# A change to a kernel

A Trainium2 kernel in raw Bass. Each change is traced through the code before it is run; then its result is given, and at the end why.

## The inputs

The reference program's inputs, by name, type and shape:

~~~text
dense_ctx: float32 [512, 16]
ids: int32 [512, 32]
tbl_0: float32 [1250, 32]
tbl_1: float32 [12500, 32]
tbl_2: float32 [125000, 32]
tbl_3: float32 [12500, 32]
tbl_4: float32 [125000, 32]
tbl_5: float32 [12500, 32]
tbl_6: float32 [12500, 32]
tbl_7: float32 [1000, 32]
tbl_8: float32 [1000, 32]
tbl_9: float32 [12500, 32]
tbl_10: float32 [1000, 32]
tbl_11: float32 [125000, 32]
tbl_12: float32 [125000, 32]
tbl_13: float32 [12500, 32]
tbl_14: float32 [125000, 32]
tbl_15: float32 [125000, 32]
tbl_16: float32 [1000, 32]
tbl_17: float32 [1000, 32]
tbl_18: float32 [12500, 32]
tbl_19: float32 [1000, 32]
tbl_20: float32 [125000, 32]
tbl_21: float32 [1250, 32]
tbl_22: float32 [1000, 32]
tbl_23: float32 [1000, 32]
tbl_24: float32 [1250, 32]
tbl_25: float32 [1250, 32]
tbl_26: float32 [1250, 32]
tbl_27: float32 [1250, 32]
tbl_28: float32 [1000, 32]
tbl_29: float32 [1250, 32]
tbl_30: float32 [1250, 32]
tbl_31: float32 [1000, 32]
W_top1: float32 [272, 512]
b_top1: float32 [512]
W_top2: float32 [512, 256]
b_top2: float32 [256]
W_top3: float32 [256, 1]
L0_rec_filter_0: float32 [1, 1024, 128]
L0_rec_filter_1: float32 [1, 4096, 128]
~~~

## The kernel

This version passes the check below. Lines that stand in the diff are not repeated here, as marked.

~~~python
from contextlib import ExitStack
import numpy as np
import concourse.bass as bass
from concourse import mybir
BATCH, FIELDS, DIM, MAPS = 512, 32, 32, 128
DENSE, HID1, HID2 = 16, 512, 256
P = 128
TILES = BATCH // P
D_GROUP = 4
GROUPS_TILE = DIM // D_GROUP
GROUPS = TILES * GROUPS_TILE
CHUNKS = GROUPS * D_GROUP
SHIFTS = FIELDS // 2
TAIL = FIELDS // 2
KQ = SHIFTS * FIELDS // P
# ... lines 16 to 23 stand in the diff
ACT_N, DVE_N = D_GROUP * ACT_C, D_GROUP * DVE_C
ACT_RING, DVE_RING, PROD_RING = 2, 4, 2 * ACT_C
# ... lines 26 to 42 stand in the diff
        def sb(name, shape, dt=f32):
            return ctx.enter_context(nc.sbuf_tensor("sb_" + name, shape, dt))
        def sem(name):
            return ctx.enter_context(nc.semaphore(name))
        ids_sb = sb("ids", [P, TILES, FIELDS], i32)
        ids_next = sb("ids_next", [P, FIELDS], i32)
        rows_next = sb("rows_next", [P, FIELDS, DIM])
# ... lines 50 to 61 stand in the diff
        w0t_b = sb("w0t_b", [P, MAPS])
        w0t_hi = sb("w0t_hi", [P, MAPS], f32r)
        w0t_r = sb("w0t_r", [P, MAPS], f32r)
        ident = sb("ident", [P, P])
        ident_r = sb("ident_r", [P, P], f32r)
        c1_hi = sb("c1_hi", [P, 2, D_GROUP * P], f32r)
        c1_lo = sb("c1_lo", [P, 2, D_GROUP * P], f32r)
        w1_raw = sb("w1_raw", [P, FIELDS, MAPS])
        w1_hi = sb("w1_hi", [P, FIELDS * MAPS], f32r)
        w1_lo = sb("w1_lo", [P, FIELDS * MAPS], f32r)
        prod = sb("prod", [P, PROD_RING, BANK])
        gpair = sb("gpair", [P, 2 * BANK])
        gsum = sb("gsum", [P, D_GROUP, BANK])
        gfold = sb("gfold", [P, D_GROUP, BANK // 2])
        acc = sb("acc", [P, 2, D_GROUP, 2 * MAPS])
        c2 = sb("c2", [P, D_GROUP, MAPS])
        s1 = sb("s1", [P, TILES, D_GROUP * P])
        s2 = sb("s2", [P, TILES, D_GROUP * MAPS])
        wt1 = sb("wt1", [P, 2, HID1])
        wt1_d = sb("wt1_d", [DENSE, HID1])
        wt2 = sb("wt2", [P, HID1 // P, HID2])
        wt3 = sb("wt3", [P, HID2 // P])
        bt1 = sb("bt1", [P, HID1 // P])
        bt2 = sb("bt2", [P, HID2 // P])
        dense_sb = sb("dense", [P, TILES, DENSE])
        dense_t = sb("dense_t", [DENSE, BATCH])
        f1 = sb("f1", [P, BATCH])
        f2b = sb("f2b", [P, TILES, MAPS])
        f2 = sb("f2", [P, BATCH])
        s_half = sb("s_half", [P, 2, TILES, 2 * P])
        h1 = sb("h1", [P, HID1 // P, BATCH])
        h2 = sb("h2", [P, HID2 // P, BATCH])
        y_sb = sb("y", [1, BATCH])
        banks = [ctx.enter_context(nc.psum_tensor(f"bank{i}", [P, BANK], f32)) for i in range(8)]
# ... lines 96 to 115 stand in the diff
            sp.dma_start(ids_sb[:, :, :], ids.rearrange("(t p) f -> p t f", p=P)).then_inc(ids_in, 16)
            sp.dma_start(w1_raw[:, :, :], w1.rearrange("(h m) n -> m h n", m=MAPS)).then_inc(w1_in, 16)
            sp.dma_start(wt1[:, :, :], w_top1[0:2 * P, :].rearrange("(k p) n -> p k n", p=P)).then_inc(mlp_in, 16)
            sp.dma_start(wt1_d[:, :], w_top1[2 * P:2 * P + DENSE, :]).then_inc(mlp_in, 16)
            sp.dma_start(wt2[:, :, :], w_top2.rearrange("(k p) n -> p k n", p=P)).then_inc(mlp_in, 16)
            sp.dma_start(wt3[:, :], w_top3.rearrange("(k p) o -> p (k o)", p=P),
                         allow_slow_non_contiguous=True).then_inc(mlp_in, 16)
            sp.dma_start(bt1[:, :], b_top1.rearrange("(k p) -> p k", p=P),
                         allow_slow_non_contiguous=True).then_inc(mlp_in, 16)
# ... lines 125 to 130 stand in the diff
        @block.gpsimd
        def _(pool):
            def wait(semaphore, value):
                if not isinstance(value, int) or value > 0:
                    pool.wait_ge(semaphore, value)
            def settle():
                pool.sem_inc(settled, 1)
            def gather(src_ids, f):
                nc.gpsimd.indirect_dma_start(
                    out=rows_next[:, f, :], out_offset=None, in_=tables[f],
                    in_offset=bass.IndirectOffsetOnAxis(ap=src_ids, axis=0)).then_inc(gathered[f // F_BLOCK], 16)
            def switch_tile(t):
                for block_sem in gathered:
                    pool.wait_ge(block_sem, 16 * F_BLOCK * (t + 1))
                pool.wait_ge(xs_ready, GROUPS_TILE * t)
                pool.wait_ge(row_steps, ROW_STEPS * GROUPS_TILE * t)
                settle()
                nc.gpsimd.tensor_copy(emb[:, :, :], rows_next[:, :, :].rearrange("p f d -> p d f")).then_inc(emb_ready, 1)
                pool.wait_ge(emb_ready, t)
# ... lines 150 to 170 stand in the diff
            def add_products(g, c):
                wait(sums, SUM_N * g + 2 * c)
                if c == 0:
                    wait(folded, g)
                pool.wait_ge(products, ACT_N * g + ACT_C * (c + 1))
                both = prod[:, (c % 2) * ACT_C:(c % 2 + 1) * ACT_C, :].rearrange("p k n -> p (k n)")
                nc.gpsimd.tensor_tensor(out=gpair[:, :], in0=both[:, 0:2 * BANK], in1=both[:, 2 * BANK:4 * BANK],
                                        op=ALU.add).then_inc(sums, 1)
                pool.wait_ge(sums, SUM_N * g + 2 * c + 1)
                nc.gpsimd.tensor_tensor(out=gsum[:, c, :], in0=gpair[:, 0:BANK], in1=gpair[:, BANK:2 * BANK],
                                        op=ALU.add).then_inc(sums, 1)
            def fold(g):
                pool.wait_ge(sums, SUM_N * (g + 1))
                wait(final_steps, 3 * g)
                nc.gpsimd.tensor_tensor(out=gfold[:, :, :], in0=gsum[:, :, 0:BANK // 2], in1=gsum[:, :, BANK // 2:BANK],
                                        op=ALU.add).then_inc(folded, 1)
            nc.gpsimd.memset(ident[:, :], 0.0).then_inc(ident_steps, 1)
            pool.wait_ge(ident_steps, 1)
            nc.gpsimd.affine_select(out=ident[:, :], in_=ident[:, :], compare_op=ALU.not_equal, fill=1.0, base=0,
                                    pattern=[[-1, P]], channel_multiplier=1).then_inc(ident_steps, 1)
            pool.wait_ge(ids_in, 16)
            for f in range(FIELDS):
                gather(ids_sb[:, 0, f:f + 1], f)
            pool.wait_ge(emb_first, BLOCKS)
            stage_rows(0, 0, 0)
            stage_scalars(0, 0)
            stage_rows(1, 1, D_GROUP)
            def batch_tile(t, last):
                for j in range(GROUPS_TILE):
                    g = GROUPS_TILE * t + j
                    for c in range(D_GROUP):
                        q = D_GROUP * j + c
                        if not last:
                            if q == 0:
# ... lines 205 to 222 stand in the diff
            batch_tile(0, False)
            with pool.Fori(1, TILES - 1) as t:
                batch_tile(t, False)
# ... lines 226 to 256 stand in the diff
                    hi, lo = (x[:, parity, c * P:(c + 1) * P] for x in (c1_hi, c1_lo))
# ... lines 258 to 266 stand in the diff
                            k = ACT_C * c + ACT_BANKS.index(hq)
                            if not (first and k < ACT_RING):
                                pe.wait_ge(products, ACT_N * g + k + 1 - ACT_RING)
                            bank, full = ps_act[k % ACT_RING], act_full
                        else:
                            k = DVE_C * c + DVE_BANKS.index(hq)
                            if not (first and k < DVE_RING):
                                pe.wait_ge(stt_done, STT_N * g + H_BANK * (k + 1 - DVE_RING))
                            bank, full = ps_dve[k % DVE_RING], dve_full
                        cols = slice(hq * BANK, (hq + 1) * BANK)
                        nc.tensor.matmul(bank[:, :], hi, w1_hi[:, cols], start=True, stop=False)
                        nc.tensor.matmul(bank[:, :], hi, w1_lo[:, cols], start=False, stop=False)
                        nc.tensor.matmul(bank[:, :], lo, w1_hi[:, cols], start=False, stop=True).then_inc(full, 1)
            def turn_features(tiles):
                part = mlp_part(tiles)
                if part == 0:
                    pe.wait_ge(mlp_in, 16 * MLP_DMAS)
                else:
                    pe.wait_ge(h2_ready, HID2 // P)
                for i, t in enumerate(range(tiles.start, tiles.stop)):
                    last = nc.tensor.transpose(ps_turn[0:DENSE, i * P:(i + 1) * P], dense_sb[:, t, :], ident[:, :])
                last.then_inc(mlp_turned, 1)
                pe.wait_ge(mlp_fold, 4 * (part + 1))
                for i, t in enumerate(range(tiles.start, tiles.stop)):
                    last = nc.tensor.transpose(ps_c1[:, i * P:(i + 1) * P], f2b[:, t, :], ident[:, :])
                last.then_inc(mlp_turned, 1)
            def mlp(tiles):
                part, cols = mlp_part(tiles), slice(tiles.start * P, tiles.stop * P)
                n = cols.stop - cols.start
                pe.wait_ge(mlp_copied, 2 * (part + 1))
                for m in range(HID1 // P):
                    if m == 2:
                        pe.wait_ge(products, ACT_N * GROUPS)
                    if m == 2 and part:
                        pe.wait_ge(y_ready, part)
                    maps, bank = slice(m * P, (m + 1) * P), banks[m]
                    nc.tensor.matmul(bank[:, 0:n], wt1[:, 0, maps], f1[:, cols], start=True, stop=False)
                    nc.tensor.matmul(bank[:, 0:n], wt1[:, 1, maps], f2[:, cols], start=False, stop=False)
                    nc.tensor.matmul(bank[:, 0:n], wt1_d[:, maps], dense_t[:, cols], start=False, stop=True).then_inc(h1_full, 1)
                for m in range(HID2 // P):
                    for k in range(HID1 // P):
                        if m == 0:
                            pe.wait_ge(h1_ready, HID1 // P * part + max(k, 1) + 1)
                        last = nc.tensor.matmul(banks[m][:, 0:n], wt2[:, k, m * P:(m + 1) * P], h1[:, k, cols],
                                                start=k == 0, stop=k == HID1 // P - 1)
                    last.then_inc(h2_full, 1)
                for k in range(HID2 // P):
                    pe.wait_ge(h2_ready, HID2 // P * part + k + 1)
                    last = nc.tensor.matmul(banks[2][0:1, 0:n], wt3[:, k:k + 1], h2[:, k, cols], start=k == 0, stop=k == HID2 // P - 1)
# ... lines 316 to 365 stand in the diff
                            continue
                        i = ACT_BANKS.index(hq)
                        k = ACT_C * c + i
                        if i == 0 and (c >= 2 or not first):
                            act.wait_ge(sums, SUM_N * g + 2 * (c - 2) + 1)
                        act.wait_ge(act_full, ACT_N * g + k + 1)
                        for j in range(H_BANK):
                            h = hq * H_BANK + j
                            cols = slice(j * MAPS, (j + 1) * MAPS)
                            last_product = nc.scalar.activation(prod[:, k % PROD_RING, cols], ps_act[k % ACT_RING][:, cols],
                                                                ACT.Copy, scale=xs[:, parity, c, h:h + 1])
                        last_product.then_inc(products, 1)
            def copy_features(tiles):
                part, cols = mlp_part(tiles), slice(tiles.start * P, tiles.stop * P)
                n = cols.stop - cols.start
                act.wait_ge(mlp_turned, 2 * part + 1)
# ... lines 382 to 394 stand in the diff
                part, cols = mlp_part(tiles), slice(tiles.start * P, tiles.stop * P)
                n = cols.stop - cols.start
                if part:
                    copy_features(tiles)
                for m in range(HID1 // P):
                    act.wait_ge(h1_full, HID1 // P * part + m + 1)
                    nc.scalar.activation(h1[:, m, cols], banks[m][:, 0:n], ACT.Relu, bias=bt1[:, m:m + 1]).then_inc(h1_ready, 1)
                for m in range(HID2 // P):
                    act.wait_ge(h2_full, HID2 // P * part + m + 1)
                    nc.scalar.activation(h2[:, m, cols], banks[m][:, 0:n], ACT.Relu, bias=bt2[:, m:m + 1]).then_inc(h2_ready, 1)
                act.wait_ge(y_full, part + 1)
# ... lines 406 to 419 stand in the diff
            dve.wait_ge(w0_steps, 2)
            nc.vector.tensor_tensor(out=w0m[:, :, :], in0=w0m[:, :, :], in1=w0m_b[:, :, :], op=ALU.add)
# ... lines 422 to 429 stand in the diff
            for i in range(BLOCKS):
                fields = slice(i * F_BLOCK, (i + 1) * F_BLOCK)
                dve.wait_ge(gathered[i], 16 * F_BLOCK)
# ... lines 433 to 442 stand in the diff
                nc.vector.scalar_tensor_tensor(out=c1_lo[:, parity, :], in0=ps_c1[:, :], scalar=0.0,
                                               in1=c1_hi[:, parity, :].bitcast(f32), op0=ALU.max,
                                               op1=ALU.subtract).then_inc(lo_ready, 1)
                dve.wait_ge(c1_free, n)
                nc.vector.scalar_tensor_tensor(out=s1[:, tile, :], in0=ps_c1[:, :], scalar=0.0, in1=s1[:, tile, :],
                                               op0=ALU.max, op1=ALU.add).then_inc(c1_free, 1)
            def finish(n, parity, tile, step):
                if step == 0:
                    dve.wait_ge(folded, n + 1)
                    nc.vector.tensor_tensor(out=acc[:, parity, :, :], in0=acc[:, parity, :, :], in1=gfold[:, :, :],
                                            op=ALU.add).then_inc(final_steps, 1)
                elif step == 1:
                    dve.wait_ge(final_steps, 3 * n + 1)
                    nc.vector.tensor_tensor(out=c2[:, :, :], in0=acc[:, parity, :, 0:MAPS],
                                            in1=acc[:, parity, :, MAPS:2 * MAPS], op=ALU.add).then_inc(final_steps, 1)
                else:
                    dve.wait_ge(final_steps, 3 * n + 2)
                    nc.vector.scalar_tensor_tensor(out=s2[:, tile, :], in0=c2[:, :, :].rearrange("p d n -> p (d n)"),
                                                   scalar=0.0, in1=s2[:, tile, :], op0=ALU.max,
                                                   op1=ALU.add).then_inc(final_steps, 1)
            def group(g, parity, tile_next, tile_before, first=False, last=False):
                dve.wait_ge(xs_ready, g + 1)
                for c in range(D_GROUP):
                    if c == D_GROUP - 1 and not first:
# ... lines 467 to 474 stand in the diff
                            fold_features(EARLY)
                        if hq in ACT_BANKS:
                            continue
                        k = DVE_C * c + DVE_BANKS.index(hq)
                        if c == 1 and not first and k > DVE_C:
                            finish(g - 1, 1 - parity, tile_before, k - DVE_C - 1)
                        dve.wait_ge(dve_full, DVE_N * g + k + 1)
                        bank = ps_dve[k % DVE_RING]
                        for j in range(H_BANK):
                            h = hq * H_BANK + j
                            half = acc[:, parity, c, (i % 2) * MAPS:(i % 2 + 1) * MAPS]
                            source = bank[:, j * MAPS:(j + 1) * MAPS]
                            x_h = xs[:, parity, c, h:h + 1]
                            if i < 2:
                                ins = nc.vector.tensor_scalar(half, source, x_h, None, ALU.mult)
                            else:
                                dve.wait_ge(stt_done, STT_N * g + H_BANK * k + j - 1)
                                ins = nc.vector.scalar_tensor_tensor(out=half, in0=source, scalar=x_h, in1=half,
                                                                     op0=ALU.mult, op1=ALU.add)
                            ins.then_inc(stt_done, 1)
                            i += 1
            def fold_features(tiles):
                part = mlp_part(tiles)
                f1_t = f1[:, :].rearrange("p (t b) -> p t b", t=TILES)
                for m, (src, dst) in enumerate(((s2, f2b[:, tiles, :]), (s1, f1_t[:, tiles, :]))):
                    nc.vector.tensor_tensor(out=s_half[:, m, tiles, :], in0=src[:, tiles, 0:2 * P],
                                            in1=src[:, tiles, 2 * P:4 * P], op=ALU.add).then_inc(mlp_fold, 1)
                    dve.wait_ge(mlp_fold, 4 * part + 2 * m + 1)
                    nc.vector.tensor_tensor(out=dst, in0=s_half[:, m, tiles, 0:P], in1=s_half[:, m, tiles, P:2 * P],
                                            op=ALU.add).then_inc(mlp_fold, 1)
            dve.wait_ge(sums_zeroed, 2)
            for kq in range(KQ):
                make_pairs(0, kq)
            low_part(0, 0, 0)
            group(0, 0, 0, 0, first=True)
            with dve.Fori(0, (GROUPS - 2) // 2) as i:
                group(2 * i + 1, 1, (i + 1) // 4, i // 4)
                group(2 * i + 2, 0, (2 * i + 3) // 8, (2 * i + 1) // 8)
            group(GROUPS - 1, 1, None, TILES - 1, last=True)
            dve.wait_ge(stt_done, STT_N * GROUPS)
            for step in range(3):
                finish(GROUPS - 1, 1, TILES - 1, step)
            dve.wait_ge(final_steps, 3 * GROUPS)
            fold_features(LATE)
def kernel(**inputs):
    import concourse.bacc as bacc
    from concourse.bass_utils import run_bass_kernel_spmd
    nc = bacc.Bacc("TRN2", target_bir_lowering=False, num_devices=1)
    h, k = np.arange(FIELDS)[None, :], np.arange(SHIFTS + 1)[:, None]
# ... lines 524 to 546 stand in the diff
~~~

## The check

Each version is built for the chip and then run in the instruction-level simulator with its race detector on. The run must end, and the outputs must be finite and agree with the reference within bounds. A version can fail by a data race, a semaphore race, a deadlock, NaN or inf, wrong values, a read of memory that it has not written, or a refusal by the build. The simulator fills memory that was never written with NaN and refuses most reads of bytes that still belong to an earlier tile.

## Change 1, to the kernel above

~~~diff
--- before.py
+++ after.py
@@ -16,8 +16,7 @@
 BANK = 512
 H_BANK = BANK // MAPS
 HQ = FIELDS // H_BANK
-LOW_ROW = 3 * FIELDS
-TAIL_ROW = 2 * FIELDS
+TAIL_ROWS = 4 * TAIL
 ACT_BANKS = (0, 2, 4, 6)
 DVE_BANKS = tuple(hq for hq in range(HQ) if hq not in ACT_BANKS)
 ACT_C, DVE_C = len(ACT_BANKS), len(DVE_BANKS)
@@ -26,17 +25,20 @@
 STT_N = DVE_N * H_BANK
 SUM_N = 2 * D_GROUP
 assert ACT_C == 4 and ACT_N % ACT_RING == 0 and DVE_N % DVE_RING == 0 and ACT_N % PROD_RING == 0
-TURN_AT = {(0, 0): 0, (0, 3): 1, (0, 6): 2, (1, 3): 3, (1, 7): 4, (2, 3): 5}
-USES = 2 + KQ
+TURN_AT = (2, 4)
+EVACUATE_AT = (2, 5)
+PAIRS_AT = {(0, 3): 0, (0, 5): 1, (0, 7): 2, (1, 3): 3}
+LOADS = 2 * (P // FIELDS)
 L1_AT = {(1, 1): 0, (1, 5): 1, (2, 1): 2, (2, 5): 3, (2, 7): 4}
 HIGH_AT, LOW_AT = (3, 0), (3, 1)
 BLOCKS = 4
 F_BLOCK = FIELDS // BLOCKS
+GATHER_CHUNKS = 22
 EARLY = slice(0, TILES - 1)
 LATE = slice(TILES - 1, TILES)
 def mlp_part(tiles):
     return 0 if tiles == EARLY else 1
-def cin_tower(nc, dense, ids, tables, w_top1, b_top1, w_top2, b_top2, w_top3, w0_a, w0_b, select, w1, out):
+def cin_tower(nc, dense, ids, tables, w_top1, b_top1, w_top2, b_top2, w_top3, w0_a, w0_b, w1, out):
     f32, f32r, i32 = mybir.dt.float32, mybir.dt.float32r, mybir.dt.int32
     ALU, ACT = mybir.AluOpType, mybir.ActivationFunctionType
     with ExitStack() as ctx:
@@ -50,12 +52,12 @@
         emb = sb("emb", [P, DIM, FIELDS])
         xs = sb("xs", [P, 2, D_GROUP, FIELDS])
         tail_raw = sb("tail_raw", [P, D_GROUP, TAIL])
-        rows = sb("rows", [P, 2, D_GROUP, P], f32r)
-        rows_t = sb("rows_t", [P, D_GROUP * P], f32r)
+        tails = sb("tails", [P, 2, D_GROUP * TAIL_ROWS], f32r)
+        tails_t = sb("tails_t", [P, 2 * P], f32r)
+        x_rows = sb("x_rows", [P, 2, P])
+        x_t = sb("x_t", [P, P])
         x_own = sb("x_own", [P, D_GROUP * P])
         pairs = sb("pairs", [P, KQ, D_GROUP * P])
-        select_raw = sb("select_raw", [P, 1 + KQ, P])
-        select_r = sb("select_r", [P, 1 + KQ, P], f32r)
         w0m = sb("w0m", [P, KQ, MAPS])
         w0m_b = sb("w0m_b", [P, KQ, MAPS])
         w0t = sb("w0t", [P, MAPS])
@@ -96,20 +98,22 @@
         ps_turn, ps_c1 = banks[0], banks[1]
         ps_act, ps_dve = banks[2:2 + ACT_RING], banks[2 + ACT_RING:]
         ids_in, w0_in, w1_in, mlp_in = map(sem, ("ids_in", "w0_in", "w1_in", "mlp_in"))
-        w0_zeroed, sums_zeroed, select_in = map(sem, ("w0_zeroed", "sums_zeroed", "select_in"))
+        sums_zeroed = sem("sums_zeroed")
         ids_staged, emb_first, emb_ready, settled = map(sem, ("ids_staged", "emb_first", "emb_ready", "settled"))
         gathered = [sem(f"gathered_{i}") for i in range(BLOCKS)]
         ident_steps, ident_ready, w0_steps, w1_hi_ready, w1_lo_ready = map(sem, ("ident_steps", "ident_ready", "w0_steps", "w1_hi_ready", "w1_lo_ready"))
-        xs_ready, row_steps, pairs_ready, select_ready = map(sem, ("xs_ready", "row_steps", "pairs_ready", "select_ready"))
+        xs_ready, row_steps, pairs_ready, tail_used = map(sem, ("xs_ready", "row_steps", "pairs_ready", "tail_used"))
         turned, evacuated, l1_done = map(sem, ("turned", "evacuated", "l1_done"))
+        written, spread = map(sem, ("written", "spread"))
         hi_ready, lo_ready, c1_free = map(sem, ("hi_ready", "lo_ready", "c1_free"))
         act_full, dve_full, products, stt_done = map(sem, ("act_full", "dve_full", "products", "stt_done"))
         sums, folded, final_steps = map(sem, ("sums", "folded", "final_steps"))
         mlp_fold, mlp_turned, mlp_copied = map(sem, ("mlp_fold", "mlp_turned", "mlp_copied"))
         h1_full, h1_ready, h2_full, h2_ready = map(sem, ("h1_full", "h1_ready", "h2_full", "h2_ready"))
         y_full, y_ready, stored = map(sem, ("y_full", "y_ready", "stored"))
-        ROW_STEPS = 5
-        W0_DMAS, MLP_DMAS = 10, 7
+        ROW_STEPS = 4
+        W0_DMAS, MLP_DMAS = 4, 7
+        turned_x = nc.dram_tensor("turned_x", (2, 2 * FIELDS, D_GROUP * P), f32).ap()
         block = ctx.enter_context(nc.Block())
         @block.sync
         def _(sp):
@@ -125,6 +129,29 @@
             sp.dma_start(bt2[:, :], b_top2.rearrange("(k p) -> p k", p=P),
                          allow_slow_non_contiguous=True).then_inc(mlp_in, 16)
             sp.dma_start(dense_sb[:, :, :], dense.rearrange("(t p) f -> p t f", p=P)).then_inc(mlp_in, 16)
+            def spread_rows(n, parity):
+                slot, row = turned_x[parity], D_GROUP * P
+                sp.wait_ge(evacuated, 2 * n + 1)
+                if not isinstance(n, int) or n >= 2:
+                    sp.wait_ge(spread, 16 * LOADS * (n - 1))
+                for half in range(2):
+                    dst = bass.AP(slot.tensor, slot.offset + half * FIELDS * row, [[P, D_GROUP], [row, FIELDS], [1, P]])
+                    sp.dma_start(dst, x_t[:, :]).then_inc(written, 16)
+                sp.wait_ge(written, 32 * (n + 1))
+                if not isinstance(n, int) or n >= 1:
+                    sp.wait_ge(pairs_ready, KQ * n)
+                for a in range(P // FIELDS):
+                    sp.dma_start(x_own[a * FIELDS:(a + 1) * FIELDS, :], slot[0:FIELDS, :]).then_inc(spread, 16)
+                if not isinstance(n, int) or n >= 1:
+                    sp.wait_ge(l1_done, n)
+                for a in range(P // FIELDS):
+                    src = bass.AP(slot.tensor, slot.offset + a * row, [[row, FIELDS], [P // FIELDS * row, KQ], [1, row]])
+                    sp.dma_start(pairs[a * FIELDS:(a + 1) * FIELDS, :, :], src).then_inc(spread, 16)
+            spread_rows(0, 0)
+            spread_rows(1, 1)
+            with sp.Fori(1, GROUPS // 2) as i:
+                spread_rows(2 * i, 0)
+                spread_rows(2 * i + 1, 1)
             sp.wait_ge(y_ready, 2)
             sp.dma_start(out.rearrange("b o -> o b"), y_sb[:, :]).then_inc(stored, 16)
             sp.wait_ge(stored, 16)
@@ -150,21 +177,17 @@
                 settle()
             def stage_rows(n, parity, d0):
                 x = emb[:, d0:d0 + D_GROUP, :]
-                x_hi = rows[:, parity, :, 0:FIELDS]
-                spread = lambda ap: ap.unsqueeze(2).to_broadcast([P, D_GROUP, 2, TAIL])
-                x_a, x_b = spread(x[:, :, 0:TAIL]), spread(x[:, :, TAIL:2 * TAIL])
-                slots = rows[:, parity, :, TAIL_ROW:P].rearrange("p d (a s h) -> p d a s h", a=2, s=2)
+                twice = lambda ap: ap.unsqueeze(2).to_broadcast([P, D_GROUP, 2, TAIL])
+                x_a, x_b = twice(x[:, :, 0:TAIL]), twice(x[:, :, TAIL:2 * TAIL])
+                slots = tails[:, parity, :].rearrange("p (d a s h) -> p d a s h", d=D_GROUP, a=2, s=2)
                 wait(row_steps, ROW_STEPS * n)
                 settle()
-                nc.gpsimd.tensor_copy(x_hi, x).then_inc(row_steps, 1)
+                nc.gpsimd.tensor_copy(x_rows[:, parity, :].rearrange("p (d f) -> p d f", d=D_GROUP), x).then_inc(row_steps, 1)
                 nc.gpsimd.tensor_tensor(out=tail_raw[:, :, :], in0=x[:, :, 0:TAIL], in1=x[:, :, TAIL:2 * TAIL],
                                         op=ALU.mult).then_inc(row_steps, 1)
                 nc.gpsimd.tensor_tensor(out=slots[:, :, :, 0, :], in0=x_a, in1=x_b, op=ALU.mult).then_inc(row_steps, 1)
-                pool.wait_ge(row_steps, ROW_STEPS * n + 1)
-                nc.gpsimd.tensor_tensor(out=rows[:, parity, :, FIELDS:2 * FIELDS], in0=x, in1=x_hi.bitcast(f32),
-                                        op=ALU.subtract).then_inc(row_steps, 1)
                 pool.wait_ge(row_steps, ROW_STEPS * n + 3)
-                nc.gpsimd.tensor_tensor(out=slots[:, :, :, 1, :], in0=spread(tail_raw[:, :, :]),
+                nc.gpsimd.tensor_tensor(out=slots[:, :, :, 1, :], in0=twice(tail_raw[:, :, :]),
                                         in1=slots[:, :, :, 0, :].bitcast(f32), op=ALU.subtract).then_inc(row_steps, 1)
             def stage_scalars(d0, parity):
                 nc.gpsimd.tensor_copy(xs[:, parity, :, :], emb[:, d0:d0 + D_GROUP, 0:FIELDS]).then_inc(xs_ready, 1)
@@ -205,18 +228,18 @@
                                 nc.gpsimd.tensor_copy(ids_next[:, :], ids_sb[:, t + 1, :]).then_inc(ids_staged, 1)
                                 pool.wait_ge(ids_staged, t + 1)
                                 settle()
-                            if q < 24:
-                                for f in range(q * FIELDS // 24, (q + 1) * FIELDS // 24):
+                            if q < GATHER_CHUNKS:
+                                for f in range(q * FIELDS // GATHER_CHUNKS, (q + 1) * FIELDS // GATHER_CHUNKS):
                                     gather(ids_next[:, f:f + 1], f)
                         if c == 1 and not (last and j == GROUPS_TILE - 1):
                             wait(products, ACT_N * g)
                             wait(stt_done, STT_N * g)
                             settle()
                             stage_scalars(D_GROUP * ((j + 1) % GROUPS_TILE), (j + 1) % 2)
-                        if c == 2 and not (last and j >= GROUPS_TILE - 2):
+                        if c == 1 and not (last and j >= GROUPS_TILE - 2):
                             if j == GROUPS_TILE - 2:
                                 switch_tile(t + 1)
-                            pool.wait_ge(turned, USES * g + 1)
+                            pool.wait_ge(turned, g + 1)
                             stage_rows(g + 2, j % 2, D_GROUP * ((j + 2) % GROUPS_TILE))
                         add_products(g, c)
                     fold(g)
@@ -226,31 +249,32 @@
             batch_tile(TILES - 1, True)
         @block.tensor
         def _(pe):
-            def turn(n, parity, u):
-                if u == 0:
-                    pe.wait_ge(pairs_ready, KQ * n)
-                    pe.wait_ge(row_steps, ROW_STEPS * (n + 1))
-                    for d in range(D_GROUP):
-                        last = nc.tensor.transpose(ps_turn[:, d * P:(d + 1) * P].bitcast(f32r), rows[:, parity, d, :], ident_r[:, :])
-                else:
-                    if u <= 2:
-                        pe.wait_ge(evacuated, 2 * n + u)
-                    else:
-                        pe.wait_ge(pairs_ready, KQ * n + u - 2)
-                    last = nc.tensor.matmul(ps_turn[:, :], select_r[:, u - 1, :], rows_t[:, :], start=True, stop=True)
+            def turn(n, parity):
+                pe.wait_ge(row_steps, ROW_STEPS * (n + 1))
+                if not isinstance(n, int) or n >= 1:
+                    pe.wait_ge(evacuated, 2 * n)
+                nc.tensor.transpose(ps_turn[:, 0:P], x_rows[:, parity, :], ident[:, :])
+                for j in range(2):
+                    last = nc.tensor.transpose(ps_turn[:, (j + 1) * P:(j + 2) * P].bitcast(f32r),
+                                               tails[:, parity, j * P:(j + 1) * P], ident_r[:, :])
                 last.then_inc(turned, 1)
             def layer1(n, step):
                 if step == 0:
-                    pe.wait_ge(evacuated, 2 * n + 1)
-                    pe.wait_ge(c1_free, n)
-                    nc.tensor.matmul(ps_c1[:, :], w0t_r[:, :], rows_t[:, :], start=True, stop=False)
+                    pe.wait_ge(evacuated, 2 * n + 2)
+                    if not isinstance(n, int) or n >= 1:
+                        pe.wait_ge(c1_free, n)
+                    by_parity = ps_c1[:, :].rearrange("p (j s b) -> p s j b", s=2, b=P)
+                    for s in range(2):
+                        rows = slice(s * TAIL_ROWS, (s + 1) * TAIL_ROWS)
+                        last = nc.tensor.matmul(by_parity[:, s], w0t_r[rows, :], tails_t[rows, :], start=True, stop=False)
+                    last.then_inc(tail_used, 1)
                 else:
                     kq = step - 1
                     pe.wait_ge(pairs_ready, KQ * n + step)
                     last = nc.tensor.matmul(ps_c1[:, :], w0m[:, kq, :], pairs[:, kq, :], start=False, stop=step == KQ)
                     if step == KQ:
                         last.then_inc(l1_done, 1)
-            def group(g, parity, first=False, last=False):
+            def group(g, parity, first=False, before_last=False, last=False):
                 pe.wait_ge(hi_ready, g + 1)
                 pe.wait_ge(lo_ready, g + 1)
                 for c in range(D_GROUP):
@@ -258,9 +282,9 @@
                     for hq in range(HQ):
                         if last and (c, hq) == (3, 0):
                             turn_features(EARLY)
+                        if (c, hq) == TURN_AT and not (last or before_last):
+                            turn(g + 2, parity)
                         if not last:
-                            if (c, hq) in TURN_AT:
-                                turn(g + 1, 1 - parity, TURN_AT[c, hq])
                             if (c, hq) in L1_AT:
                                 layer1(g + 1, L1_AT[c, hq])
                         if hq in ACT_BANKS:
@@ -316,50 +340,51 @@
                 last.then_inc(y_full, 1)
             pe.wait_ge(ident_steps, 2)
             pe.wait_ge(ident_ready, 1)
-            pe.wait_ge(select_ready, 1)
-            for u in range(USES):
-                turn(0, 0, u)
-            pe.wait_ge(w0_steps, 4)
+            turn(0, 0)
+            turn(1, 1)
+            pe.wait_ge(w0_steps, 5)
             for step in range(KQ + 1):
                 layer1(0, step)
             pe.wait_ge(w1_hi_ready, 1)
             pe.wait_ge(w1_lo_ready, 1)
             group(0, 0, first=True)
-            with pe.Fori(0, (GROUPS - 2) // 2) as i:
+            with pe.Fori(0, (GROUPS - 2) // 2 - 1) as i:
                 group(2 * i + 1, 1)
                 group(2 * i + 2, 0)
+            group(GROUPS - 3, 1)
+            group(GROUPS - 2, 0, before_last=True)
             group(GROUPS - 1, 1, last=True)
             mlp(EARLY)
             turn_features(LATE)
             mlp(LATE)
         @block.scalar
         def _(act):
-            act.dma_start(select_raw[:, :, :], select.rearrange("s p m -> p s m")).then_inc(select_in, 16)
             for src, dst in (w0_a, w0m), (w0_b, w0m_b):
                 act.dma_start(dst[:, :, :], src[0:KQ * P, :].rearrange("(k p) n -> p k n", p=P)).then_inc(w0_in, 16)
-            act.wait_ge(w0_zeroed, 2)
             for src, dst in (w0_a, w0t), (w0_b, w0t_b):
-                for row in range(TAIL_ROW, P, TAIL):
-                    act.dma_start(dst[row:row + TAIL, :], src[KQ * P:KQ * P + TAIL, :]).then_inc(w0_in, 16)
+                repeated = bass.AP(src.tensor, src.offset + KQ * P * MAPS, [[0, P // TAIL], [MAPS, TAIL], [1, MAPS]])
+                act.dma_start(dst[:, :], repeated).then_inc(w0_in, 16)
             act.wait_ge(w1_in, 16)
             nc.scalar.activation(w1_hi[:, :], w1_raw[:, :, :].rearrange("p h n -> p (h n)"), ACT.Copy).then_inc(w1_hi_ready, 1)
-            def evacuate(n, u):
-                if u == 0:
-                    act.wait_ge(l1_done, n)
-                else:
-                    act.wait_ge(pairs_ready, KQ * n)
-                act.wait_ge(turned, USES * n + u + 1)
-                nc.scalar.activation((x_own if u else rows_t)[:, :], ps_turn[:, :], ACT.Copy).then_inc(evacuated, 1)
+            def evacuate(n):
+                later = not isinstance(n, int) or n >= 1
+                act.wait_ge(turned, n + 1)
+                if later:
+                    act.wait_ge(written, 32 * n)
+                nc.scalar.activation(x_t[:, :], ps_turn[:, 0:P], ACT.Copy).then_inc(evacuated, 1)
+                if later:
+                    act.wait_ge(tail_used, n)
+                nc.scalar.activation(tails_t[:, :], ps_turn[:, P:3 * P], ACT.Copy).then_inc(evacuated, 1)
             def high_part(n, parity):
                 act.wait_ge(l1_done, n + 1)
                 nc.scalar.activation(c1_hi[:, parity, :], ps_c1[:, :], ACT.Relu).then_inc(hi_ready, 1)
-            def group(g, parity, first=False, last=False):
+            def group(g, parity, first=False, before_last=False, last=False):
                 act.wait_ge(xs_ready, g + 1)
                 for c in range(D_GROUP):
                     for hq in range(HQ):
+                        if (c, hq) == EVACUATE_AT and not (last or before_last):
+                            evacuate(g + 2)
                         if not last:
-                            if TURN_AT.get((c, hq), 2) < 2:
-                                evacuate(g + 1, TURN_AT[c, hq])
                             if (c, hq) == HIGH_AT:
                                 high_part(g + 1, 1 - parity)
                         if hq not in ACT_BANKS:
@@ -382,13 +407,15 @@
                 nc.scalar.activation(dense_t[:, cols], ps_turn[0:DENSE, 0:n], ACT.Copy).then_inc(mlp_copied, 1)
                 act.wait_ge(mlp_turned, 2 * part + 2)
                 nc.scalar.activation(f2[:, cols], ps_c1[:, 0:n], ACT.Copy).then_inc(mlp_copied, 1)
-            for u in range(2):
-                evacuate(0, u)
+            evacuate(0)
             high_part(0, 0)
+            evacuate(1)
             group(0, 0, first=True)
-            with act.Fori(0, (GROUPS - 2) // 2) as i:
+            with act.Fori(0, (GROUPS - 2) // 2 - 1) as i:
                 group(2 * i + 1, 1)
                 group(2 * i + 2, 0)
+            group(GROUPS - 3, 1)
+            group(GROUPS - 2, 0, before_last=True)
             group(GROUPS - 1, 1, last=True)
             copy_features(EARLY)
             for tiles in (EARLY, LATE):
@@ -406,14 +433,10 @@
                 nc.scalar.activation(y_sb[:, cols], banks[2][0:1, 0:n], ACT.Copy).then_inc(y_ready, 1)
         @block.vector
         def _(dve):
-            nc.vector.memset(w0t[:, :], 0.0).then_inc(w0_zeroed, 1)
-            nc.vector.memset(w0t_b[:, :], 0.0).then_inc(w0_zeroed, 1)
             nc.vector.memset(s1[:, :, :], 0.0).then_inc(sums_zeroed, 1)
             nc.vector.memset(s2[:, :, :], 0.0).then_inc(sums_zeroed, 1)
             dve.wait_ge(ident_steps, 2)
             nc.vector.tensor_copy(ident_r[:, :], ident[:, :]).then_inc(ident_ready, 1)
-            dve.wait_ge(select_in, 16)
-            nc.vector.tensor_copy(select_r[:, :, :], select_raw[:, :, :]).then_inc(select_ready, 1)
             dve.wait_ge(w0_in, 16 * W0_DMAS)
             nc.vector.memset(w0m_b[0:FIELDS, 0, :], 0.0).then_inc(w0_steps, 1)
             nc.vector.tensor_tensor(out=w0t[:, :], in0=w0t[:, :], in1=w0t_b[:, :], op=ALU.add).then_inc(w0_steps, 1)
@@ -422,8 +445,10 @@
             nc.vector.tensor_copy(w0t_hi[:, :], w0t[:, :])
             nc.vector.tensor_copy(w0t_r[:, :], w0t[:, :]).then_inc(w0_steps, 1)
             dve.wait_ge(w0_steps, 3)
-            nc.vector.tensor_tensor(out=w0t_r[LOW_ROW:P, :], in0=w0t[LOW_ROW:P, :], in1=w0t_hi[LOW_ROW:P, :].bitcast(f32),
-                                    op=ALU.subtract).then_inc(w0_steps, 1)
+            for row in range(TAIL_ROWS // 2, P, TAIL_ROWS):
+                rows = slice(row, row + TAIL_ROWS // 2)
+                nc.vector.tensor_tensor(out=w0t_r[rows, :], in0=w0t[rows, :], in1=w0t_hi[rows, :].bitcast(f32),
+                                        op=ALU.subtract).then_inc(w0_steps, 1)
             dve.wait_ge(w1_hi_ready, 1)
             nc.vector.tensor_tensor(out=w1_lo[:, :], in0=w1_raw[:, :, :].rearrange("p h n -> p (h n)"),
                                     in1=w1_hi[:, :].bitcast(f32), op=ALU.subtract).then_inc(w1_lo_ready, 1)
@@ -433,10 +458,8 @@
                 nc.vector.tensor_copy(emb[:, :, fields], rows_next[:, fields, :].rearrange("p f d -> p d f")).then_inc(emb_first, 1)
             def make_pairs(n, kq):
                 if kq == 0:
-                    dve.wait_ge(l1_done, n)
-                    dve.wait_ge(evacuated, 2 * (n + 1))
-                dve.wait_ge(turned, USES * n + kq + 3)
-                nc.vector.tensor_tensor(out=pairs[:, kq, :], in0=ps_turn[:, :], in1=x_own[:, :],
+                    dve.wait_ge(spread, 16 * LOADS * (n + 1))
+                nc.vector.tensor_tensor(out=pairs[:, kq, :], in0=pairs[:, kq, :], in1=x_own[:, :],
                                         op=ALU.mult).then_inc(pairs_ready, 1)
             def low_part(n, parity, tile):
                 dve.wait_ge(hi_ready, n + 1)
@@ -467,8 +490,8 @@
                         dve.wait_ge(final_steps, 3 * g)
                     i = 0
                     for hq in range(HQ):
-                        if TURN_AT.get((c, hq), 0) >= 2 and not last:
-                            make_pairs(g + 1, TURN_AT[c, hq] - 2)
+                        if (c, hq) in PAIRS_AT and not last:
+                            make_pairs(g + 1, PAIRS_AT[c, hq])
                         if (c, hq) == LOW_AT and not last:
                             low_part(g + 1, 1 - parity, tile_next)
                         if last and (c, hq) == (2, 0):
@@ -524,23 +547,17 @@
     other = (h + k) % FIELDS
     rows_a = (h * FIELDS + other).reshape(-1)[:SHIFTS * FIELDS + TAIL]
     rows_b = (other * FIELDS + h).reshape(-1)[:SHIFTS * FIELDS + TAIL]
-    select = np.zeros((1 + KQ, P, KQ, FIELDS), np.float32)
-    for s in range(1 + KQ):
-        for a in range(P // FIELDS):
-            for b in range(FIELDS):
-                f = b if s == 0 else other[(s - 1) * (P // FIELDS) + a, b]
-                select[s, [f, FIELDS + f], a, b] = 1.0
     filter_0 = np.asarray(inputs["L0_rec_filter_0"])[0]
     arrays = {"dense_ctx": inputs["dense_ctx"], "ids": inputs["ids"]}
     arrays |= {f"tbl_{f}": inputs[f"tbl_{f}"] for f in range(FIELDS)}
     arrays |= {name: inputs[name] for name in ("W_top1", "b_top1", "W_top2", "b_top2", "W_top3")}
     arrays |= {"w0_a": filter_0[rows_a], "w0_b": filter_0[rows_b],
-               "select": select.reshape(1 + KQ, P, P), "w1": np.asarray(inputs["L0_rec_filter_1"])[0]}
+               "w1": np.asarray(inputs["L0_rec_filter_1"])[0]}
     arrays = {name: np.ascontiguousarray(a) for name, a in arrays.items()}
     ap = {name: nc.dram_tensor(name, a.shape, mybir.dt.from_np(a.dtype), kind="ExternalInput").ap()
           for name, a in arrays.items()}
     y = nc.dram_tensor("y", (BATCH, 1), mybir.dt.float32, kind="ExternalOutput").ap()
     cin_tower(nc, ap["dense_ctx"], ap["ids"], [ap[f"tbl_{f}"] for f in range(FIELDS)], ap["W_top1"], ap["b_top1"],
-              ap["W_top2"], ap["b_top2"], ap["W_top3"], ap["w0_a"], ap["w0_b"], ap["select"], ap["w1"], y)
+              ap["W_top2"], ap["b_top2"], ap["W_top3"], ap["w0_a"], ap["w0_b"], ap["w1"], y)
     r = run_bass_kernel_spmd(nc, [arrays], core_ids=[0])
     return r.results[0]["y"]
~~~

### Trace

1. Hunks in order:
 - Constants: `TAIL_ROWS = 64`, `TURN_AT`, `EVACUATE_AT`, `PAIRS_AT`, `LOADS = 8`, `GATHER_CHUNKS = 22`. `USES` and `select` go.
 - SBUF: `tails`, `tails_t`, `x_rows` and `x_t` replace `rows`, `rows_t` and the select buffers.
 - Semaphores: `tail_used`, `written`, `spread` come. `w0_zeroed`, `select_in`, `select_ready` go. `ROW_STEPS` becomes 4 and `W0_DMAS` 4. DRAM gains `turned_x`.
 - SP: `spread_rows` writes `turned_x`, then loads `x_own` and `pairs`.
 - Pool: four row steps per group, gathers in 22 chunks, `stage_rows` at c == 1.
 - PE: `turn` is three transposes. `layer1` step 0 is two K=64 matmuls into `ps_c1`. The last groups are peeled.
 - ACT: tail weights by one repeated-source DMA each, `evacuate` in two parts, peeled groups.
 - DVE: `w0t_r` low rows in two pieces, and `make_pairs` multiplies `pairs` in place.
 - Host: `select` is removed.

2. Does the DRAM round trip give the right pairs? `x_rows` column d*32+f becomes partition d*32+f of `x_t`. The write pattern `[[P, D_GROUP], [row, FIELDS], [1, P]]` puts it at slot row f, column d*128+b, and the second half repeats it at row 32+f. The load starts at row a and steps 1 in h and 4 in kq, so partition a*32+h holds row h+a+4*kq. The maximum is 31+3+12 = 46, below 64. Modulo 32 this is `other[4*kq+a, h]`, and the weight row kq*128+a*32+h is the same pair. The data agree. The 2-D `x_t[:, :]` against the 3-D destination has equal counts, 128*128 = 4*32*128; the Trainium skill does not say whether the builder wants equal shapes.

3. Can `spread` or `written` be met early? Group n adds 8*16 = 128 to `spread`. `make_pairs(n, 0)` waits for 128*(n+1), the complete total. Loads for n+1 cannot start before that, because `sp.wait_ge(pairs_ready, KQ * n)` gates them for each n from 1. For n=2 the slot reuse wait is 128: loads of group 1 are outstanding, but they were issued only after `pairs_ready` 4, which followed `spread` 128. So the group 0 loads had already landed. `written` gets 32 per group, and `evacuate(n)` waits for 32*n before overwriting `x_t`. Each wait covers a full DMA total, as the skill page on DMA requires. Closed.

4. Are `x_own` and `pairs` reused safely? `x_own` is loaded after all four multiplies of n-1. `pairs` is loaded after `sp.wait_ge(l1_done, n)`, so PE has read the group n-1 data. DVE waits on all eight loads before its first in-place multiply, and PE waits for each `pairs_ready` step. Closed.

5. Can the startup stall? Pool stages rows 0 and 1, giving `row_steps` 8. PE `turn(0)` needs 4. ACT `evacuate(0)` takes `turned` 1 and gives `evacuated` 2, which lets `turn(1)` run. SP takes `evacuated` 1, writes and loads. DVE gets `spread` 128 and makes pairs. PE then needs `w0_steps` 5. The printed increments are memset 1, `w0t` add 2, `w0t_r` copy 3, and the two low pieces 4 and 5. `layer1(0)` gives `l1_done` 1, `high_part(0)` runs, and `evacuate(1)` has `tail_used` 1 and `written` 32 reachable. No cycle.

6. What of a middle trip, g=10? Pool at c == 1 waits `turned` 11, then stages rows 12. PE at (2,4) waits `row_steps` 52 and `evacuated` 24; `evacuate(11)` was in group 9. ACT at (2,5) waits `turned` 13, `written` 384 and `tail_used` 12. The last comes from `layer1(11, 0)` at (1,1) of group 10. `spread_rows(11)` loads its pairs after `l1_done` 11, given in group 9, so DVE at (0,3) can proceed. At the end PE's Fori covers groups 1 to 28, then 29, 30 and 31. The last turn is 31, issued in group 29, and SP's loop also ends at 31. No deadlock.

7. Does the earlier tile switch overrun gathers or `emb`? At j=6, c=1, q is 25, and the last gather chunk is q=21. Scalars for g+1 are staged just before, making `xs_ready` 8(t+1), and `row_steps` 32(t+1) covers group 8t+7. Closed.

8. Do tail rows and weights line up? Each d owns 64 columns as (a, s, h). Transpose j puts d=2j at partitions 0 to 63 and d=2j+1 at 64 to 127. Low weights go to rows 32 to 63 and 96 to 127, the a=1 slots. The repeated source fills all 128 rows of `w0t` and `w0t_b`, so removing the memsets leaves no unwritten row. Both SBUF inputs of the DVE subtract share a quadrant. The two matmul outputs are `by_parity[:, s]`: columns 0-127 and 256-383 for s=0, and 128-255 and 384-511 for s=1. Addresses are right.

9. What do the accumulation flags do in `layer1` step 0? Both loop trips issue `nc.tensor.matmul(by_parity[:, s], w0t_r[rows, :], tails_t[rows, :], start=True, stop=False)`. The Trainium skill's PSUM page states that `first_mm` clears the written bits of the whole 2 KiB bank in each quadrant written, whatever columns are addressed, and leaves the data. `ps_c1` is one bank of 512 fp32 and both outputs have 128 partitions.
 - s=0: all bits cleared, then the columns of d=0 and d=2 written and their bits set.
 - s=1: all bits cleared, d=0 and d=2 included, then only the bits of d=1 and d=3 set.
 - step 1: `nc.tensor.matmul(ps_c1[:, :], w0m[:, kq, :], pairs[:, kq, :], start=False, ...)` over all 512 columns. It adds on d=1 and d=3, but overwrites d=0 and d=2.
 - steps 2 to 4 accumulate everywhere.

10. Could a later line restore the loss? Steps 1 to 4 carry shifts 0 to 15 only. The shift-16 products of 16 fields live only in the tail matmuls. `high_part` and `low_part` both read `ps_c1` as it stands, so their split reproduces the wrong value. The old code had one `start=True` matmul over the full bank, with no such loss. Here half of the embedding dimensions lose 16 of 528 pair products in every group. The values are finite, and the error enters `s1`, `c1_hi`, `c1_lo`, layer 2 and then `out`.

11. Is there also a collision between the two matmuls? They use contraction rows 0-63 and 64-127, two row tiles writing the same bank and quadrants, with no wait between them. The skill's PSUM page warns that different row tiles may not write one bank at once. That is a real hazard on the chip; whether the simulator overlaps two PE instructions so finely is not shown. It is possible, while step 9 holds in strict PE order too.

12. The remaining PSUM place: the three transposes in `ps_turn` accumulate nothing, so cleared bits do no harm there. `turn` waits for both evacuations of the previous group.

13. Weighing: the new DRAM exchange is ordered. The certain fault is the second `start=True` in `ps_c1`, which makes the first pair matmul overwrite the tails of d=0 and d=2. The row-tile collision ranks second as possible, and a shape refusal third. The forecast is a run that ends with finite but wrong outputs.

Verdict before the run: it gives wrong values (chance of passing: 8 in 100).

### Result

The version failed with a data race.

~~~text
PsumBankConflict: PSUM bank conflict (core 0): PE WRITE(bank1) and the earlier PE WRITE(bank1) both use PSUM bank 1, partitions 0-31, and nothing orders them: the earlier instruction is PE instruction #7 and engine PE is only synchronized with PE instructions through #3. PSUM collision: two Tensor Engine matmuls from different row tiles (stationary operands at SBUF partitions 0 and 64, tiling mode 64x128) write the same PSUM bank quadrant (partitions 0-127 and 0-127) without ordering. The PE array runs different row tiles of one tiling mode concurrently; on trn2 this is NRT error 1004 (PSUM_COLLISION) at 4 or more fp32 columns per matmul and silently wrong sums at 1-2 columns.
Prior Instruction I-1661 :  PE Matmult wait:S[evacuated]>=2 out=[dt.float32@bank1_set:[[512, 128], [256, 2], [1, 128]]] in=[dt.float32r@sb_tails_t_set:[[256, 64], [1, 256]], dt.float32r@sb_w0t_r_set:[[128, 64], [1, 128]]] start_tensor_calc=True stop_tensor_calc=False tile_size=(64, 128) tile_position=(0, 0) 
Current Instruction I-1662 :  PE Matmult out=[dt.float32@bank1_set+128:[[512, 128], [256, 2], [1, 128]]] in=[dt.float32r@sb_tails_t_set+16384:[[256, 64], [1, 256]], dt.float32r@sb_w0t_r_set+8192:[[128, 64], [1, 128]]] start_tensor_calc=True stop_tensor_calc=False tile_size=(64, 128) tile_position=(64, 0)  update:S[tail_used]++1
~~~

## Trying a fix

Step 11 found it: the matmuls with operands at partitions 0 and 64, I-1661 and I-1662 (PE #7 the earlier), write bank 1 unordered. The repair tried here is a completion wait between them, plus one clear of the bank, because step 9's second `start=True` would otherwise surface next.

~~~diff
--- before.py
+++ after.py
@@ -267,6 +267,7 @@
                     for s in range(2):
                         rows = slice(s * TAIL_ROWS, (s + 1) * TAIL_ROWS)
-                        last = nc.tensor.matmul(by_parity[:, s], w0t_r[rows, :], tails_t[rows, :], start=True, stop=False)
-                    last.then_inc(tail_used, 1)
+                        if s:
+                            pe.wait_ge(tail_used, 2 * n + 1)
+                        nc.tensor.matmul(by_parity[:, s], w0t_r[rows, :], tails_t[rows, :], start=s == 0, stop=False).then_inc(tail_used, 1)
                 else:
                     kq = step - 1
@@ -374,5 +375,5 @@
                 nc.scalar.activation(x_t[:, :], ps_turn[:, 0:P], ACT.Copy).then_inc(evacuated, 1)
                 if later:
-                    act.wait_ge(tail_used, n)
+                    act.wait_ge(tail_used, 2 * n)
                 nc.scalar.activation(tails_t[:, :], ps_turn[:, P:3 * P], ACT.Copy).then_inc(evacuated, 1)
             def high_part(n, parity):
~~~

The second row tile starts only after the first has completed. The first clears all four quadrants of bank 1; the second finds its columns' bits clear, overwrites them, and leaves the first's bits set, so the pair matmuls add everywhere. `tail_used` now rises by two per group, and `evacuate` waits for 2n, complete before its next increment. The main risk is a later fault in the DRAM exchange, since the run stopped early. Chance of passing: 84 in 100.

The patched version passed the check.

The pass confirms that the `tail_used` wait between the row tiles, together with `start=s == 0`, satisfies the check; the patched version was not run on a chip. The patch cures the collision by supplying a completion wait. It gives up the overlap of the two tail matmuls. "would otherwise surface next" is not proven by a run, because the flag was never tested alone. A separate semaphore could have left the wait in `evacuate` at n.

## Why change 1 failed

The skill's PSUM page states the deciding rule: different row tiles of one tiling mode may not write one bank quadrant without ordering, and disjoint columns do not exempt them. Before the change, `layer1` step 0 was one full-height matmul over all of `ps_c1`: one row tile, so no second write needed ordering, and one `start=True`.

A chip would be harmed: the page measured error 1004 at 4 or more fp32 columns, and each matmul here writes 256.

The trace in hindsight. Step 11 left the collision as "possible" because "whether the simulator overlaps two PE instructions so finely is not shown". Step 13 then ranked it below the flags and forecast a run that ends with wrong outputs; that forecast was false, because the race detector stopped the run. The message asks only for missing order, not for an observed overlap, so two row tiles, one bank and no wait between them settled the matter. The collision is met at the first `layer1(0, 0)`, before any output is compared.

Step 9 stands by the skill's PSUM page, but its fault was not run to its result. The counts in steps 5, 6 and 7 hold for the version they trace; the patch doubles those of `tail_used`.

To carry over. When two matmuls write one PSUM bank, as when a full-height matmul is split by contraction rows, compare the start partitions of the operands and the quadrants written: different row tiles of one tiling mode that write the same quadrant need ordering, even on disjoint columns. Then check separately that a second `start=True` does not clear the first part's written bits while a later matmul still has to add to that part.
